# A change to a kernel

A Trainium2 kernel in raw Bass. Each change is traced through the code before it is run; then its result is given, and at the end why.

## The inputs

The reference program's inputs, by name, type and shape:

~~~text
r_items: int32 [2048]
r_users: int32 [2048]
r_history_users: int32 [2048, 100]
L0_rec_item_table: float32 [12500, 128]
L0_rec_user_table: float32 [62500, 128]
L0_rec_W1: float32 [384, 1024]
L0_rec_b1: float32 [1024]
L0_rec_g1: float32 [1024]
L0_rec_be1: float32 [1024]
L0_rec_a1: float32 [1]
L0_rec_W2: float32 [1024, 512]
L0_rec_b2: float32 [512]
L0_rec_g2: float32 [512]
L0_rec_be2: float32 [512]
L0_rec_a2: float32 [1]
L0_rec_W3: float32 [512, 1]
L0_rec_b3: float32 [1]
~~~

## The kernel

This version passes the check below. Parts that the changes do not touch are left out, as marked.

~~~python
import itertools
from contextlib import ExitStack
import concourse.bass as bass
from concourse import mybir
P = 128
F32 = mybir.dt.float32
I32 = mybir.dt.int32
ALU = mybir.AluOpType
ACT = mybir.ActivationFunctionType
AX_X = mybir.AxisListType.X
GROUP = 4
GROUPS = 4
RING = GROUP * GROUPS
# ... lines 14 to 20 stand in the diff
CHUNK = 256
FILLERS = (10, 8)
SIGNED = 6
def recommender_kernel(nc, items, users, history, item_table, user_table, W1, b1, g1, be1, a1,
                       W2, b2, g2, be2, a2, W3, b3, out):
    B, HIST = history.shape
    N_ITEM, D = item_table.shape
    N_USER = user_table.shape[0]
    D_IN, D1 = W1.shape
    D2 = W2.shape[1]
    TILES = B // P
    KX, M1, M2 = D_IN // P, D1 // P, D2 // P
# ... lines 33 to 39 stand in the diff
    Z_POOL = 1
    EARLY = 8
    LOW, HIGH = HIST // 2, HIST - MIN_SLOTS
    BINS = HIGH - LOW + 1
    LAST, LAST_ITEM = N_USER - 1, N_ITEM - 1
# ... lines 45 to 51 stand in the diff
            return ctx.enter_context(nc.sbuf_tensor(name, shape, dt))
        def sem(name):
            return ctx.enter_context(nc.semaphore(name))
        h1 = sb("h1", [P, M1, B])
        w1 = sb("w1", [P, KX, D1])
        w2 = sb("w2", [P, M1, D2])
        wide = sb("wide", [P, 4 * B])
        work = sb("work", [P, 3 * M1 * CHUNK])
        WHOSE, OUT = HIST, HIST + 2
        ROW = HIST + 4
        people = wide[:, 0:TILES * ROW].rearrange("p (t x) -> p t x", x=ROW)
        at = TILES * ROW
        own_rows = [wide[:, at + i * TILES * D:at + (i + 1) * TILES * D].rearrange("p (s d) -> p s d", d=D) for i in range(2)]
        at += 2 * TILES * D
        slot_no = wide[:, at:at + COLS]
# ... lines 67 to 82 left out
        raw = work[:, COLS:COLS + GROUP * PAIRS]
        score = work[:, COLS + GROUP * PAIRS:COLS + 2 * GROUP * PAIRS]
# ... lines 85 to 130 left out
        rows = sb("rows", [P, RING, D])
        dev_sq = rows.rearrange("p j d -> p (j d)")
        assert RING * D >= M1 * CHUNK
        prod = sb("prod", [P, GROUP, D])
# ... lines 135 to 145 left out
        both_T = sb("both_T", [P, 3 * P])
        pooled_T = sb("pooled_T", [P, P])
        ident = sb("ident", [P, P])
        mean_of1 = sb("mean_of1", [P, P])
        ones = sb("ones", [P, P])
# ... lines 151 to 156 left out
        bias3 = sb("bias3", [P, 1])
        stats1 = sb("stats1", [P, M1, TILES, 6])
# ... lines 159 to 165 stand in the diff
        shift1 = sb("shift1", [P, M1])
        scale2 = sb("scale2", [P, M2])
        shift2 = sb("shift2", [P, M2])
# ... lines 169 to 174 stand in the diff
        var2 = sb("var2", [P, TILES])
        inv2 = sb("inv2", [P, TILES])
# ... lines 177 to 179 left out
        root_dry = sb("root_dry", [P, 1])
# ... lines 181 to 183 left out
        b1c, g1c, be1c = (par[:, i * M1:(i + 1) * M1] for i in range(3))
        b2c, g2c, be2c, w3c = (par[:, 3 * M1 + i * M2:3 * M1 + (i + 1) * M2] for i in range(4))
        ps = ctx.enter_context(nc.psum_tensor("ps", [P, 8, 512], F32))
# ... lines 187 to 199 left out
        hist_sign = [ps[:, 4 + 2 * i:6 + 2 * i, :].rearrange("p a f -> p (a f)")[:, 0:n_idx // 2] for i in range(2)]
        in_bin = ps[:, 4, 0:BINS * TILES].rearrange("p (c t) -> p c t", t=TILES)
        rows_ps = ps[:, 6, 0:ROW]
        own_ps = ps[:, 7, 0:2 * D]
        filler_ps = ps[:, 7, 3 * P:4 * P]
        par_ps = ps[:, 2, 256:256 + n_par]
        pooled_ps = ps[:, 1, 0:P]
        quarter_ps = ps[:, 1, :].rearrange("p (q d) -> p q d", d=D)
        l1_ps = ps[:, 2:4, :].rearrange("p a (m b) -> p (a m) b", b=P)
        user_now = ps[:, 4, 0:D]
        turn_ps = ps[:, 5, 0:3 * P]
        l2_ps = [ps[:, 2 * i:2 * i + 2, :].rearrange("p a (m b) -> p (a m) b", b=CHUNK) for i in range(2)]
        idle_ps = ps[:, 0, 0:P]
# ... lines 213 to 218 stand in the diff
        weighted_ps = [ps[:, i, :] for i in (5, 6, 7, 1, 2)]
        RING_W = 5
# ... lines 221 to 237 left out
        dried = sem("dried")
# ... lines 239 to 253 left out
        par_ready = sem("par_ready")
# ... lines 255 to 257 left out
        slot_no_made = sem("slot_no_made")
# ... lines 259 to 265 left out
        arrived = sem("arrived")
        stream_over = sem("stream_over")
# ... lines 268 to 274 left out
        dotted = sem("dotted")
        scored = sem("scored")
# ... lines 277 to 284 stand in the diff
        pooled_kept = sem("pooled_kept")
        l1_done = sem("l1_done")
        l1_kept = sem("l1_kept")
        stats_done = sem("stats_done")
        passed = sem("passed")
        aggregated = sem("aggregated")
        bn_rooted = [sem(f"bn_rooted{n}") for n in (1, 2)]
        bn_step = [sem(f"bn_step{n}") for n in (1, 2)]
        bn_ready = [sem(f"bn_ready{n}") for n in (1, 2)]
        normed_act = sem("normed_act")
        normed_other = sem("normed_other")
        normed_first = sem("normed_first")
        col_step = sem("col_step")
        col_summed = sem("col_summed")
        avg_ready = sem("avg_ready")
# ... lines 300 to 305 stand in the diff
        rooted = sem("rooted")
        arg_ready = sem("arg_ready")
# ... lines 308 to 338 left out
        def hold(eng, semaphore, value):
            if not isinstance(value, int) or value > 0:
                eng.wait_ge(semaphore, value)
        def hold_apart(eng, semaphore, value):
            hold(eng, semaphore, value)
            if not isinstance(value, int):
                eng.sem_inc(passed, 1)
# ... lines 346 to 349 left out
        def chunk(c):
            return slice(spans[c][0], spans[c][0] + spans[c][1])
        def tiles_of(c):
            return range(spans[c][0] // P, (spans[c][0] + spans[c][1]) // P)
        def dev_of(c):
            return dev[c % 3][:, 0:M1 * spans[c][1]]
        def by_block(flat, m):
            return flat.rearrange("p (m b) -> p m b", m=m)
# ... lines 358 to 364 stand in the diff
            return sum(len(by_other(x)) for x in range(1, c + 1))
        block = ctx.enter_context(nc.Block())
        @block.sync
        def _(sp):
            for i, of in enumerate((users, items)):
                sp.dma_start(ids_raw[:, i * TILES:(i + 1) * TILES], of.rearrange("(p t) -> p t", t=TILES)).then_inc(ids_loaded[i], 16)
            for i in range(2):
                half = slice(i * M1, (i + 1) * M1)
                sp.dma_start(hist_raw.rearrange("p (t h) -> p t h", h=HIST)[:, half, :],
                             history.rearrange("(p t) h -> p t h", t=TILES)[:, half, :]).then_inc(hist_loaded[i], 16)
            sp.dma_start(last_row[:, :], user_table[LAST:LAST + 1, :].to_broadcast([P, D])).then_inc(last_loaded, 16)
            sp.dma_start(last_item[:, :], item_table[LAST_ITEM:LAST_ITEM + 1, :].to_broadcast([P, D])).then_inc(last_loaded, 16)
            at = 0
            for v, m in ((b1, M1), (g1, M1), (be1, M1), (b2, M2), (g2, M2), (be2, M2)):
                sp.dma_start(par_rows[at:at + m, :], v.rearrange("(m p) -> m p", p=P)).then_inc(par_loaded, 16)
                at += m
            sp.dma_start(par_rows[at:at + M2, :], W3.rearrange("(m p) a -> m (p a)", p=P)).then_inc(par_loaded, 16)
            for i, a in enumerate((a1, a2)):
                sp.dma_start(alphas[:, i:i + 1], a.rearrange("(a b) -> a b", a=1).to_broadcast([P, 1])).then_inc(alphas_loaded, 16)
            sp.dma_start(bias3[:, :], b3.rearrange("(a b) -> a b", a=1).to_broadcast([P, 1])).then_inc(alphas_loaded, 16)
            sp.dma_start(w1[:, :, :], W1.rearrange("(k p) n -> p k n", p=P)).then_inc(w1_loaded, 16)
# ... lines 386 to 472 left out
            def normalise(c):
                for k in by_other(c):
                    nc.gpsimd.tensor_scalar(h1[:, k, chunk(c)], h1[:, k, chunk(c)], scale1[:, k:k + 1],
                                            shift1[:, k:k + 1], ALU.mult, ALU.add).then_inc(normed_other, 1)
# ... lines 477 to 528 left out
        def _(dve):
# ... lines 530 to 696 left out
            def layer1_stats(t):
                dve.wait_ge(l1_kept, M1 * (t + 1))
                for m in range(M1):
                    nc.vector.bn_stats(stats1[:, m, t, :], h1[:, m, t * P:(t + 1) * P]).then_inc(stats_done, 1)
            def weigh(g, t, op, bound, feed=False, round_no=None):
                hold(dve, arrived, g * GROUP + GROUP)
                at = bass.ds((g & (GROUPS - 1)) * GROUP, GROUP)
                pair = bass.ds(g * GROUP + t * GROUP, GROUP)
# ... lines 705 to 710 left out
                nc.vector.tensor_reduce(raw[:, pair], prod[:, :, :], AX_X, ALU.add).then_inc(dotted, 1)
                if round_no is not None:
                    hand_top(col, sorted_before[t] + round_no)
                hold(dve, dotted, g + (t + 1))
                nc.vector.scalar_tensor_tensor(score[:, pair], slot_no[:, bass.ds(g * GROUP, GROUP)], bound, raw[:, pair],
                                               op, ALU.mult).then_inc(scored, 1)
                if round_no is not None:
                    cut_top(t + 1, sorted_before[t] + round_no)
                if feed:
# ... lines 720 to 735 stand in the diff
                if t:
                    begin.append(dve.snap(begin[t] + next_slots))
                if t and not last:
                    next_slots = slots_of(t + 1)
                g0, g1 = begin[t] >> 2 if t else 0, begin[t + 1] >> 2
                assert GROUP == 4
                if t:
                    hold(dve, scored, g0 + t)
# ... lines 744 to 772 left out
                if last:
                    for i in range(GROUPS):
                        weigh(group(i), t, ALU.is_ge, from_begin, True)
                        if i in (1, 2):
                            dve.wait_ge(stats_done, M1 * (t - 1))
                            for m in range((i - 1) * 4, i * 4):
# ... lines 779 to 786 stand in the diff
                    rounds = rounds_of(next_slots)
                    sorted_before.append(sorted_before[t] + rounds)
# ... lines 789 to 821 left out
                if t < TILES - 1:
                    weigh(g1, t, ALU.is_lt, ends_f[:, t + 1:t + 2])
# ... lines 824 to 852 stand in the diff
            for k in by_other(0):
                nc.vector.tensor_scalar(h1[:, k, chunk(0)], h1[:, k, chunk(0)], scale1[:, k:k + 1],
                                        shift1[:, k:k + 1], ALU.mult, ALU.add).then_inc(normed_first, 1)
            def center(c):
                w = spans[c][1]
                dve.wait_ge(avg_ready, c + 1)
                if c >= 3:
                    dve.wait_ge(dice_done, 2 * (c - 2))
                nc.vector.tensor_tensor(by_block(dev_of(c), M1), h1[:, :, chunk(c)],
                                        avg_ps[c % 2][:, 0:w].unsqueeze(1).to_broadcast([P, M1, w]),
                                        ALU.subtract).then_inc(dev_ready, 1)
            def halve_squares(c, first):
# ... lines 865 to 878 stand in the diff
                if first:
                    dve.wait_ge(normed_act, sum(M1 - len(by_other(x)) for x in range(c + 1)))
                    dve.wait_ge(normed_other, others(c))
                    if c > DIRECT:
                        dve.wait_ge(col_summed, c - DIRECT)
                    nc.vector.tensor_tensor(half, h1[:, 0:4, chunk(c)], h1[:, 4:8, chunk(c)], ALU.add).then_inc(col_step, 1)
                else:
                    dve.wait_ge(col_step, 2 * (c - DIRECT) + 1)
                    nc.vector.tensor_tensor(half[:, 0:2, :], half[:, 0:2, :], half[:, 2:4, :], ALU.add).then_inc(col_step, 1)
                    dve.wait_ge(col_step, 2 * (c - DIRECT) + 2)
                    if c > DIRECT:
                        dve.wait_ge(avg_ready, c)
                    nc.vector.tensor_tensor(col_sum[:, 0:w], half[:, 0, :], half[:, 1, :], ALU.add).then_inc(col_summed, 1)
            def scale(c):
                w = spans[c][1]
                dve.wait_ge(rooted, c + 1)
                m = M1 if c else M1 // 2
                for k in range(0, M1, m):
                    of = by_block(dev_of(c), M1)[:, k:k + m, :]
                    nc.vector.tensor_tensor(of, of, inv_ps[c % 2][:, 0:w].unsqueeze(1).to_broadcast([P, m, w]),
                                            ALU.mult).then_inc(arg_ready, 1)
            def mix(c):
                if c == 0:
                    dve.wait_ge(par_ready, 6)
                for half in (slice(0, 4), slice(4, M1)):
                    dve.wait_ge(gated, c + 2 if c else half.stop // 4)
                    nc.vector.scalar_tensor_tensor(h1[:, half, chunk(c)], by_block(dev_of(c), M1)[:, half, :], over[:, 0:1],
                                                   h1[:, half, chunk(c)], ALU.add, ALU.mult).then_inc(dice_done, 1)
            def count_chunk(c):
                at, users_at = stats_of(c)
# ... lines 909 to 925 stand in the diff
            for c in range(3, N_SPANS):
                halve_squares(c, True)
                if c + 1 < N_SPANS:
                    halve_blocks(c + 1, True)
                halve_squares(c, False)
                if c + 1 < N_SPANS:
                    halve_blocks(c + 1, False)
# ... lines 933 to 938 left out
            at, users_at = stats_of(N_SPANS - 1)
            for k in range(M2):
                dve.wait_ge(l2_kept, M2 * (N_SPANS - 1) + k + 1)
                nc.vector.bn_stats(stats2[:, k, at, :], h2[:, k, users_at]).then_inc(l2_stats_done, 1)
                dve.wait_ge(l2_stats_done, M2 * (N_SPANS - 2) + k + 1)
                nc.vector.bn_aggr(mv[:, k, :], stats2[:, k, :, :].rearrange("p t s -> p (t s)")).then_inc(bn_step[1], 1)
            dve.wait_ge(bn_rooted[1], 1)
            nc.vector.tensor_tensor(scale2[:, :], bn_r[:, 0:M2], g2c, ALU.mult).then_inc(bn_step[1], 1)
            dve.wait_ge(bn_step[1], M2 + 1)
# ... lines 948 to 997 left out
        def _(act):
# ... lines 999 to 1012 left out
            for i, half in enumerate(halves):
                act.wait_ge(hist_fixed, i + 1)
                nc.scalar.activation(hist_low[:, half], hist_fix[:, half], ACT.Relu, scale=-1.0,
                                     bias=half_no[:, 0:1]).then_inc(keys_low, 1)
            for i, half in enumerate(halves):
                act.wait_ge(keys_low, i + 1)
                nc.scalar.activation(people[:, i * M1:(i + 1) * M1, 0:HIST],
                                     hist_low[:, half].rearrange("p (t h) -> p t h", h=HIST), ACT.Relu, scale=-1.0,
                                     bias=last_no[:, 0:1]).then_inc(keys_fixed, 1)
# ... lines 1022 to 1030 left out
            for i in range(2):
                with act.Fori(0, more_of(act, i)) as s:
                    hold(act, own_landed[i], s * 16 + (OWN_SLOTS + 1) * 16)
                    nc.scalar.activation(own_rows[i][:, bass.ds(s + OWN_SLOTS, 1), :], next_row[:, i, :], ACT.Copy).then_inc(own_moved[i], 1)
            act.wait_ge(last_loaded, 32)
# ... lines 1036 to 1045 stand in the diff
            def scale_rows(g, t):
                if not isinstance(g, int):
                    g = act.snap(g).with_bounds(max_val=HIST * (t + 1) // GROUP - 1)
                hold(act, scored, g + (t + 1))
                hold(act, pair_summed, g + (GROUPS if t == TILES - 1 else 1))
                at = (g & (GROUPS - 1)) * (GROUP * D)
                pair = g * GROUP + t * GROUP
                if not isinstance(g, int):
                    at, pair = act.snap(at), act.snap(pair)
                for j in range(GROUP):
                    to = end_rows[:, j, :] if t == TILES - 1 else scaled[:, bass.ds(at + j * D, D)]
                    sc = nc.scalar.activation(to, rows_flat[:, bass.ds(at + j * D, D)], ACT.Copy,
                                              scale=score[:, bass.ds(pair + j, 1)])
                sc.then_inc(rows_free, 1)
            def scale_end(g, t):
                last = t == TILES - 1
                g = act.snap(g).with_bounds(max_val=HIST * (t + 1) // GROUP - 1)
                if last:
                    hold(act, pair_summed, g + GROUPS)
# ... lines 1065 to 1075 stand in the diff
                begin.append(end_of(act, t))
                g0, g1 = begin[t] >> 2 if t else 0, begin[t + 1] >> 2
# ... lines 1078 to 1080 left out
                nc.scalar.activation(last_scaled[:, :], last_row[:, :], ACT.Copy,
                                     scale=last_weight[:, 0:1]).then_inc(last_ready, 1)
                for i in range(GROUPS):
                    scale_rows(g0 + i, t)
                    if i == 0:
                        act.wait_ge(turned, t + 1)
                        n = 3 * P if t else 2 * P
                        nc.scalar.activation(both_T[:, 0:n], turn_ps[:, 0:n], ACT.Copy).then_inc(both_kept, 1)
                    elif t and i < 3:
                        keep_layer1(t - 1, 4 * i - 4)
                    elif i == 1:
                        keep_rows(1)
                with act.Fori(g0 + GROUPS, g1) as g:
# ... lines 1094 to 1099 stand in the diff
                act.wait_ge(pooled, t + 1)
                if t < TILES - 1:
# ... lines 1102 to 1114 stand in the diff
                    if k not in by_other(c):
                        nc.scalar.activation(h1[:, k, chunk(c)], h1[:, k, chunk(c)], ACT.Identity,
# ... lines 1117 to 1141 stand in the diff
                    act.wait_ge(arg_ready, c + 2 if c else k + 1)
                    of = dev_of(c)[:, k * n:(k + 1) * n]
                    nc.scalar.activation(of, of, ACT.Sigmoid).then_inc(gated, 1)
            def keep_layer2(c):
                w = spans[c][1]
                for k in range(M2):
# ... lines 1148 to 1165 stand in the diff
                keep_layer2(c - 2)
                take_root(c)
                if c + 2 < N_SPANS:
                    normalise(c + 2)
                open_gate(c)
            keep_layer2(N_SPANS - 2)
            keep_layer2(N_SPANS - 1)
            act.wait_ge(bn_step[1], M2)
            nc.scalar.activation(bn_r[:, 0:M2], mv[:, 0:M2, 1], ACT.Abs_reciprocal_sqrt, bias=bn_eps[:, 0:1]).then_inc(bn_rooted[1], 1)
            act.wait_ge(bn_ready[1], 1)
            def normalise_z(k, of):
                nc.scalar.activation(h2[:, k, of], h2[:, k, of], ACT.Identity, bias=shift2[:, k:k + 1],
                                     scale=scale2[:, k:k + 1]).then_inc(z_normed, 1)
# ... lines 1179 to 1186 left out
            nc.scalar.activation(inv2[:, 0:EARLY], var2[:, 0:EARLY], ACT.Abs_reciprocal_sqrt).then_inc(rooted2, 1)
# ... lines 1188 to 1194 left out
        def _(pe):
# ... lines 1196 to 1258 left out
            pe.sem_inc(pair_summed, GROUPS)
            def keep_busy(count):
                for _ in range(count):
                    nc.tensor.matmul(idle_ps, ident[:, :], ident[:, :], start=True, stop=True)
            def layer1_own(t, blocks):
                if blocks.start == 0:
                    pe.wait_ge(both_kept, t + 1)
                if t:
                    pe.wait_ge(l1_kept, M1 * (t - 1) + blocks.stop)
                for m in blocks:
                    for k, of in ((0, P), (2, 0)):
                        nc.tensor.matmul(l1_ps[:, m, :], w1[:, k, m * P:(m + 1) * P], both_T[:, of:of + P],
                                         start=(k == 0 and m == blocks.start), stop=False, skip_group_check=True)
            def layer1_pooled(t):
                if t == TILES - 1:
                    pe.wait_ge(pooled_kept, t + 1)
                else:
                    pe.wait_ge(both_kept, t + 2)
                for m in range(M1):
# ... lines 1278 to 1284 stand in the diff
                    g = pe.snap(g).with_bounds(max_val=HIST * (t + 1) // GROUP - 1)
                at = (g & (GROUPS - 1)) * (GROUP * D)
                if not isinstance(g, int) and t < TILES - 1:
                    at = pe.snap(at)
                hold(pe, rows_free, g + 1)
                if t == TILES - 1:
                    for j in range(GROUP):
                        mm = nc.tensor.matmul(pooled_ps, end_rows[:, j, :], ident[:, :], start=(first and j == 0), stop=False,
                                              skip_group_check=True)
                else:
                    mm = nc.tensor.matmul(ps[:, 1, :], ident[:, :], scaled[:, bass.ds(at, GROUP * D)], start=first, stop=False,
                                          skip_group_check=True)
# ... lines 1297 to 1303 stand in the diff
                else:
                    pe.wait_ge(end_scaled, t + 1)
                    mm = nc.tensor.matmul(quarter_ps, ident[:, :], end_rows[:, :, :], start=False, stop=False,
                                          skip_group_check=True)
                mm.then_inc(pooled, 1)
            for t in range(TILES):
# ... lines 1310 to 1321 left out
                if t:
                    pe.wait_ge(both_kept, t)
                    for q in range(GROUP):
                        nc.tensor.matmul(turn_ps[:, 2 * P:3 * P], quarters[:, q, :], ident[:, :], start=(q == 0), stop=(q == GROUP - 1),
                                         skip_group_check=True)
# ... lines 1327 to 1338 left out
                elif t + 2 < TILES:
                    place_keys(t + 2, 0)
                add_rows(g0 + 2, t)
                layer1_own(t, range(0, 4))
                add_rows(g0 + 3, t)
# ... lines 1344 to 1349 stand in the diff
                    place_keys(t + 2, 1)
                if t == TILES - 1:
# ... lines 1352 to 1357 left out
            pe.wait_ge(slot_no_made, 4)
            pe.wait_ge(l1_kept, M1 * TILES)
            def product(c, o):
                w = spans[c][1]
                if o == 0 and c >= 2:
                    pe.wait_ge(l2_kept, M2 * (c - 1))
                for k in range(M1):
                    if o == 0 and k % 4 == 0:
                        pe.wait_ge(dice_done, 2 * c + k // 4 + 1)
                    mm = nc.tensor.matmul(l2_ps[c % 2][:, o, 0:w], w2[:, k, o * P:(o + 1) * P], h1[:, k, chunk(c)],
                                          start=(k == 0), stop=(k == M1 - 1))
                if o % 2:
                    mm.then_inc(l2_done, 1)
            def average(c, blocks):
                w = spans[c][1]
                if c >= 2:
                    pe.wait_ge(dev_ready, c - 1)
                for k in blocks:
                    if k in by_other(c):
                        pe.wait_ge(normed_other if c else normed_first, (others(c - 1) if c else 0) + k - by_other(c).start + 1)
                    else:
                        pe.wait_ge(normed_act, sum(M1 - len(by_other(x)) for x in range(c)) + k + 1)
                    mm = nc.tensor.matmul(avg_ps[c % 2][:, 0:w], mean_of1[:, :], h1[:, k, chunk(c)],
                                          start=(k == 0), stop=(k == M1 - 1))
                if blocks.stop == M1:
                    mm.then_inc(avg_ready, 1)
            def average_sum(c):
                pe.wait_ge(dev_ready, c - 1)
# ... lines 1386 to 1415 stand in the diff
                    variance(c + 1)
                product(c, 1)
                if c + 2 < N_SPANS:
                    average_sum(c + 2)
                product(c, 2)
                product(c, 3)
# ... lines 1422 to 1504 left out
~~~

## The check

Each version is built for the chip and then run in the instruction-level simulator with its race detector on. The run must end, and the outputs must be finite and agree with the reference within bounds. A version can fail by a data race, a semaphore race, a deadlock, NaN or inf, wrong values, a read of memory that it has not written, or a refusal by the build. The simulator fills memory that was never written with NaN and refuses most reads of bytes that still belong to an earlier tile. The race detector takes semaphore waits and drains, with what follows from them, as order. Queue order serves between TensorE's matmuls and transposes, except in the row-tile case below; on another engine it does not order a compute instruction's write after an earlier compute instruction's read, whatever the distance. It also counts as data races, when nothing orders them, two engines on one PSUM bank and 32-partition quadrant, reads included; two matmuls from different row tiles of one tiling mode into one bank and quadrant; and two Pool instructions in which different Q7 cores both read or both write the same 16 partitions, the cores being counted from each operand's start partition. A wait on an engine's compute instruction covers its earlier compute instructions. Most reads of SBUF or PSUM bytes last written under another tensor's name are refused, padding included.

## Change 1, to the kernel above

~~~diff
--- before.py
+++ after.py
@@ -14,7 +14,7 @@
 MIN_SLOTS = 20
 FIRST_SLOTS = RING + 4 * GROUP
 TOP = 8
-END_PARTS = ((0, 2), (2, 1))
+END_SLOTS = GROUP - 1
 OWN_SLOTS = 5
 DICE_EPS = 0.001
 BN_EPS = 1e-05
@@ -33,7 +33,8 @@
     spans = [(0, P), (P, P)] + [(b, CHUNK) for b in range(CHUNK, B, CHUNK)]
     N_SPANS = len(spans)
     NARROW = 2
-    DIRECT = 4
+    DIRECT = 3
+    ROOT_D1 = 32.0
     QUARTER = 4 * P
     Z_DVE = 2
     FIRST = 2 * P
@@ -45,7 +46,7 @@
     SLOTS = TILES * HIST
     COLS = SLOTS + HIST + 2 * RING
     PAIRS = SLOTS // GROUP + TILES + 1
-    assert D == P and D_IN == 3 * P and B % CHUNK == 0 and TILES * P == B
+    assert ROOT_D1 * ROOT_D1 == D1 and D == P and D_IN == 3 * P and B % CHUNK == 0 and TILES * P == B
     assert CHUNK == 2 * P and N_USER % 2 == 0 and BINS * TILES <= 512 and 2 * TILES * TILES <= 512
     with ExitStack() as ctx:
         def sb(name, shape, dt=F32):
@@ -159,7 +160,6 @@
         stats2 = sb("stats2", [P, M2, N_SPANS - 1, 6])
         mv = sb("mv", [P, M1, 2])
         mv_end = sb("mv_end", [P, M1, 2])
-        bn_v = sb("bn_v", [P, M1])
         bn_r = sb("bn_r", [P, M1])
         bn_m = sb("bn_m", [P, M1])
         scale1 = sb("scale1", [P, M1])
@@ -169,6 +169,11 @@
         col_sum = sb("col_sum", [P, CHUNK])
         sq_sum = sb("sq_sum", [P, CHUNK])
         var_eps = sb("var_eps", [P, 1])
+        pivot = sb("pivot", [P, 3])
+        mean_sq = sb("mean_sq", [P, 2, P])
+        var_sum = sb("var_sum", [P, 2, P])
+        end_live = sb("end_live", [P, END_SLOTS])
+        end_score = sb("end_score", [P, END_SLOTS])
         bn_eps = sb("bn_eps", [P, 1])
         stats3 = sb("stats3", [P, TILES, 6])
         mv3 = sb("mv3", [P, TILES, 2])
@@ -213,6 +218,8 @@
         avg_ps = [ps[:, 4 + 3 * i, 0:CHUNK] for i in range(2)]
         inv_ps = [ps[:, 5, i * CHUNK:(i + 1) * CHUNK] for i in range(2)]
         var_ps = ps[:, 6, 0:CHUNK]
+        sq_ps = [ps[:, 6, c * P:(c + 1) * P] for c in range(2)]
+        pivot_ps = ps[:, 6, 2 * P:2 * P + M1]
         counted_ps = [ps[:, i, :] for i in range(3)]
         turned_ps = [ps[:, 3 + i, :] for i in range(2)]
         y_ps = ps[:, 0, 0:TILES]
@@ -277,8 +284,7 @@
         slot_scaled = sem("slot_scaled")
         rows_free = sem("rows_free")
         end_scaled = sem("end_scaled")
-        end_multiplied = sem("end_multiplied")
-        end_dotted = sem("end_dotted")
+        end_marked = sem("end_marked")
         end_scored = sem("end_scored")
         pair_summed = sem("pair_summed")
         pooled = sem("pooled")
@@ -300,6 +306,11 @@
         dev_ready = sem("dev_ready")
         squared = sem("squared")
         first_squared = sem("first_squared")
+        squares_summed = sem("squares_summed")
+        mean_squared = sem("mean_squared")
+        var_found = sem("var_found")
+        pivot_summed = sem("pivot_summed")
+        pivot_step = sem("pivot_step")
         sq_step = sem("sq_step")
         sq_summed = sem("sq_summed")
         var_ready = sem("var_ready")
@@ -358,7 +369,7 @@
         def stats_of(c):
             return () if c == 0 else (0, slice(0, CHUNK)) if c == 1 else (c - 1, chunk(c))
         def by_other(c):
-            return range(3, M1) if c == 0 else range(0, M1) if c in (2, 4) else range(5, M1) if c == 3 else range(M1 - 2, M1)
+            return range(0, M1) if c < 5 else range(M1 - 2, M1)
         def z_before(q):
             return 0 if q == 0 else 2 * (M2 - Z_DVE) if q == 1 else 2 * (M2 - Z_DVE) + M2 - Z_POOL + (q - 2) * M2
         def others(c):
@@ -720,16 +731,14 @@
                     nc.vector.tensor_copy(slot_idx[:, at], stream[:, bass.ds(g * GROUP + RING, GROUP)]).then_inc(idx_ready, 1)
             next_slots = slots_of(1)
             def weigh_end(g, t, bound):
-                for i, (j, n) in enumerate(END_PARTS):
-                    hold(dve, arrived, g * GROUP + (j + n))
-                    part = bass.ds(g * GROUP + (t * GROUP + j), n)
-                    nc.vector.tensor_tensor(prod[:, j:j + n, :], rows[:, bass.ds((g & (GROUPS - 1)) * GROUP + j, n), :],
-                                            user_now.unsqueeze(1).to_broadcast([P, n, D]), ALU.mult).then_inc(end_multiplied, 1)
-                    dve.wait_ge(end_multiplied, i + 1)
-                    nc.vector.tensor_reduce(raw[:, part], prod[:, j:j + n, :], AX_X, ALU.add).then_inc(end_dotted, 1)
-                    dve.wait_ge(end_dotted, i + 1)
-                    nc.vector.scalar_tensor_tensor(score[:, part], slot_no[:, bass.ds(g * GROUP + j, n)], bound, raw[:, part],
-                                                   ALU.is_lt, ALU.mult).then_inc(end_scored, 1)
+                nc.vector.tensor_scalar(end_live[:, :], slot_no[:, bass.ds(g * GROUP, END_SLOTS)], bound, None,
+                                        ALU.is_lt).then_inc(end_marked, 1)
+                dve.wait_ge(end_marked, 1)
+                for j in range(END_SLOTS):
+                    hold_apart(dve, arrived, g * GROUP + (j + 1))
+                    nc.vector.scalar_tensor_tensor(prod[:, j, :], rows[:, bass.ds((g & (GROUPS - 1)) * GROUP + j, 1), :].squeeze(1),
+                                                   end_live[:, j:j + 1], user_now, ALU.mult, ALU.mult,
+                                                   accum_out=end_score[:, j:j + 1]).then_inc(end_scored, 1)
             sorted_before = [first_rounds]
             for t in range(TILES):
                 last = t + 1 == TILES
@@ -779,8 +788,17 @@
                                 nc.vector.bn_aggr(mv[:, m, :], stats1[:, m, 0:t - 1, :].rearrange("p t s -> p (t s)")).then_inc(bn_step[0], 1)
                     layer1_stats(t - 1)
                     dve.wait_ge(stats_done, M1 * t)
+                    dve.wait_ge(bn_step[0], M1)
+                    nc.vector.memset(stats1[:, :, t - 2, 3], float((TILES - 2) * P)).then_inc(bn_step[0], 1)
+                    nc.vector.tensor_tensor(stats1[:, :, t - 2, 4], mv[:, :, 0], b1c, ALU.subtract).then_inc(bn_step[0], 1)
+                    nc.vector.tensor_scalar(stats1[:, :, t - 2, 5], mv[:, :, 1], float((TILES - 2) * P), None, ALU.mult).then_inc(bn_step[0], 1)
                     means = stats1[:, :, t - 1, :].rearrange("p m (h s) -> p m h s", s=3)[:, :, :, 1]
                     nc.vector.tensor_tensor(means, means, b1c.unsqueeze(2).to_broadcast([P, M1, 2]), ALU.subtract).then_inc(bn_step[0], 1)
+                    dve.wait_ge(pivot_summed, 1)
+                    nc.vector.tensor_reduce(pivot[:, 0:1], pivot_ps, AX_X, ALU.add).then_inc(pivot_step, 1)
+                    dve.wait_ge(pivot_step, 1)
+                    for i, by in enumerate((-1.0, -ROOT_D1)):
+                        nc.vector.tensor_scalar(pivot[:, 1 + i:2 + i], pivot[:, 0:1], by, None, ALU.mult).then_inc(pivot_step, 1)
                     with dve.Fori(GROUPS, g1 - g0) as r:
                         weigh(group(r), t, ALU.is_ge, from_begin, True)
                 elif t == 0:
@@ -824,29 +842,24 @@
                 else:
                     weigh_end(g1, t, ends_f[:, t + 1:t + 2])
             for m in range(M1):
-                if m % 4 == 0:
-                    dve.wait_ge(l1_done, 2 * (TILES - 1) + m // 4 + 1)
+                if m % 2 == 0:
+                    dve.wait_ge(l1_done, 2 * (TILES - 1) + m // 2 + 1)
                 nc.vector.bn_stats(stats1[:, m, TILES - 1, :], l1_ps[:, m, :]).then_inc(stats_done, 1)
+            n = M1 + 4
+            dve.wait_ge(bn_step[0], n)
+            joined = stats1.rearrange("p m t s -> p m (t s)")[:, :, (TILES - 3) * 6 + 3:TILES * 6]
             for m in range(M1):
                 dve.wait_ge(stats_done, M1 * (TILES - 1) + m + 1)
-                nc.vector.bn_aggr(mv_end[:, m, :], stats1[:, m, TILES - 2:TILES, :].rearrange("p t s -> p (t s)")).then_inc(bn_step[0], 1)
-            n = 2 * M1 + 1
-            dve.wait_ge(bn_step[0], n)
-            share = 2.0 / TILES
-            nc.vector.tensor_tensor(mv_end[:, :, 0], mv_end[:, :, 0], b1c, ALU.add).then_inc(bn_step[0], 1)
-            nc.vector.scalar_tensor_tensor(bn_v[:, :], mv[:, :, 1], float(TILES - 2) / 2, mv_end[:, :, 1], ALU.mult, ALU.add).then_inc(bn_step[0], 1)
+                nc.vector.bn_aggr(mv_end[:, m, :], joined[:, m, :]).then_inc(aggregated, 1)
+            dve.wait_ge(aggregated, M1)
+            nc.vector.tensor_tensor(bn_m[:, :], mv_end[:, :, 0], b1c, ALU.add).then_inc(bn_step[0], 1)
             dve.wait_ge(bn_step[0], n + 1)
-            nc.vector.tensor_tensor(bn_m[:, :], mv[:, :, 0], mv_end[:, :, 0], ALU.subtract).then_inc(bn_step[0], 1)
-            dve.wait_ge(bn_step[0], n + 3)
-            nc.vector.scalar_tensor_tensor(bn_r[:, :], bn_m[:, :], 1.0 - share, bn_m[:, :], ALU.mult, ALU.mult).then_inc(bn_step[0], 1)
-            nc.vector.scalar_tensor_tensor(bn_m[:, :], bn_m[:, :], 1.0 - share, mv_end[:, :, 0], ALU.mult, ALU.add).then_inc(bn_step[0], 1)
+            nc.vector.tensor_tensor(bn_m[:, :], bn_m[:, :], g1c, ALU.mult).then_inc(bn_step[0], 1)
+            dve.wait_ge(bn_rooted[0], 1)
+            dve.wait_ge(bn_step[0], n + 2)
+            nc.vector.tensor_tensor(bn_m[:, :], bn_m[:, :], bn_r[:, :], ALU.mult).then_inc(bn_step[0], 1)
+            nc.vector.tensor_tensor(scale1[:, :], bn_r[:, :], g1c, ALU.mult).then_inc(bn_step[0], 1)
             dve.wait_ge(bn_step[0], n + 4)
-            nc.vector.tensor_tensor(bn_v[:, :], bn_v[:, :], bn_r[:, :], ALU.add).then_inc(aggregated, 1)
-            dve.wait_ge(bn_rooted[0], 1)
-            nc.vector.tensor_tensor(scale1[:, :], bn_r[:, :], g1c, ALU.mult).then_inc(bn_step[0], 1)
-            dve.wait_ge(bn_step[0], n + 6)
-            nc.vector.tensor_tensor(bn_m[:, :], bn_m[:, :], scale1[:, :], ALU.mult).then_inc(bn_step[0], 1)
-            dve.wait_ge(bn_step[0], n + 7)
             nc.vector.tensor_tensor(shift1[:, :], be1c, bn_m[:, :], ALU.subtract).then_inc(bn_ready[0], 1)
             dve.wait_ge(l1_kept, M1 * TILES)
             dve.wait_ge(bn_ready[0], 1)
@@ -865,14 +878,19 @@
                 w = spans[c][1]
                 sq = by_block(dev_sq[:, 0:M1 * w], M1)
                 if first:
-                    dve.wait_ge(squared, c)
+                    dve.wait_ge(squared, c - 1)
                     nc.vector.tensor_tensor(sq[:, 0:4, :], sq[:, 0:4, :], sq[:, 4:8, :], ALU.add).then_inc(sq_step, 1)
                 else:
-                    dve.wait_ge(sq_step, 2 * c - 1)
+                    dve.wait_ge(sq_step, 2 * c - 3)
                     nc.vector.tensor_tensor(sq[:, 0:2, :], sq[:, 0:2, :], sq[:, 2:4, :], ALU.add).then_inc(sq_step, 1)
-                    dve.wait_ge(sq_step, 2 * c)
-                    dve.wait_ge(var_ready, c)
+                    dve.wait_ge(sq_step, 2 * c - 2)
+                    if c > 2:
+                        dve.wait_ge(var_ready, c - 2)
                     nc.vector.tensor_tensor(sq_sum[:, 0:w], sq[:, 0, :], sq[:, 1, :], ALU.add).then_inc(sq_summed, 1)
+            def find_variance(c):
+                dve.wait_ge(squares_summed, c + 1)
+                dve.wait_ge(mean_squared, c + 1)
+                nc.vector.tensor_tensor(var_sum[:, c, :], sq_ps[c], mean_sq[:, c, :], ALU.subtract).then_inc(var_found, 1)
             def halve_blocks(c, first):
                 w = spans[c][1]
                 half = by_block(col_tree[:, 0:4 * w], 4)
@@ -909,17 +927,19 @@
                 dve.wait_ge(l2_kept, M2 * (c + 1))
                 for k in range(M2):
                     nc.vector.bn_stats(stats2[:, k, at, :], h2[:, k, users_at]).then_inc(l2_stats_done, 1)
+            find_variance(0)
             center(0)
+            scale(0)
+            mix(0)
+            find_variance(1)
             center(1)
-            scale(0)
-            halve_squares(1, True)
-            halve_squares(1, False)
-            mix(0)
+            scale(1)
+            mix(1)
             center(2)
-            scale(1)
+            halve_blocks(3, True)
             halve_squares(2, True)
             halve_squares(2, False)
-            mix(1)
+            halve_blocks(3, False)
             scale(2)
             center(3)
             mix(2)
@@ -1036,10 +1056,11 @@
             act.wait_ge(plan_ready, 1)
             begin = [0]
             def keep_layer1(t, first):
-                act.wait_ge(l1_done, 2 * t + first // 4 + 1)
-                if t == TILES - 1:
-                    act.wait_ge(stats_done, M1 * t + first + 4)
+                if t < TILES - 1:
+                    act.wait_ge(l1_done, 2 * t + first // 4 + 1)
                 for m in range(first, first + 4):
+                    if t == TILES - 1 and m % 2 == 0:
+                        act.wait_ge(l1_done, 2 * t + m // 2 + 1)
                     nc.scalar.activation(h1[:, m, t * P:(t + 1) * P], l1_ps[:, m, :], ACT.Identity,
                                          bias=b1c[:, m:m + 1]).then_inc(l1_kept, 1)
             rows_flat = rows.rearrange("p s d -> p (s d)")
@@ -1065,11 +1086,11 @@
                 else:
                     hold(act, scored, g + (t + 1))
                 at, pair = act.snap((g & (GROUPS - 1)) * (GROUP * D)), act.snap(g * GROUP + t * GROUP)
-                for j in range(sum(n for _, n in END_PARTS) if last else GROUP):
+                for j in range(END_SLOTS if last else GROUP):
                     if last:
-                        act.wait_ge(end_scored, END_PARTS.index(max(part for part in END_PARTS if part[0] <= j)) + 1)
+                        act.wait_ge(end_scored, j + 1)
                     sc = nc.scalar.activation(end_rows[:, j, :], rows_flat[:, bass.ds(at + j * D, D)], ACT.Copy,
-                                              scale=score[:, bass.ds(pair + j, 1)])
+                                              scale=end_score[:, j:j + 1] if last else score[:, bass.ds(pair + j, 1)])
                     if last or j == GROUP - 1:
                         sc.then_inc(slot_scaled if last else end_scaled, 1)
             for t in range(TILES):
@@ -1094,6 +1115,9 @@
                     scale_rows(g, t)
                 if t + 2 < TILES:
                     keep_rows(t + 2)
+                if t == TILES - 1:
+                    act.wait_ge(dried, 1)
+                    nc.scalar.activation(root_dry[:, :], ones[:, 0:1], ACT.Abs_reciprocal_sqrt)
                 scale_end(g1, t)
                 if t == 0:
                     act.wait_ge(par_ready, 2)
@@ -1102,13 +1126,11 @@
                     nc.scalar.activation(quarters[:, :, :], quarter_ps, ACT.Copy).then_inc(pooled_kept, 1)
                 else:
                     nc.scalar.activation(pooled_T[:, :], pooled_ps, ACT.Copy).then_inc(pooled_kept, 1)
-            act.wait_ge(dried, 1)
-            nc.scalar.activation(root_dry[:, :], ones[:, 0:1], ACT.Abs_reciprocal_sqrt)
             keep_layer1(TILES - 1, 0)
             keep_layer1(TILES - 1, 4)
-            act.wait_ge(aggregated, 1)
+            act.wait_ge(aggregated, M1)
             act.wait_ge(slot_no_made, 4)
-            nc.scalar.activation(bn_r[:, :], bn_v[:, :], ACT.Abs_reciprocal_sqrt, bias=bn_eps[:, 0:1], scale=2.0 / TILES).then_inc(bn_rooted[0], 1)
+            nc.scalar.activation(bn_r[:, :], mv_end[:, :, 1], ACT.Abs_reciprocal_sqrt, bias=bn_eps[:, 0:1]).then_inc(bn_rooted[0], 1)
             act.wait_ge(bn_ready[0], 1)
             def normalise(c):
                 for k in range(M1):
@@ -1117,25 +1139,35 @@
                                              bias=shift1[:, k:k + 1], scale=scale1[:, k:k + 1]).then_inc(normed_act, 1)
             def take_root(c):
                 w = spans[c][1]
-                act.wait_ge(var_ready, c + 1)
-                if c >= 2:
+                if c < 2:
+                    act.wait_ge(var_found, c + 1)
+                else:
+                    act.wait_ge(var_ready, c - 1)
                     act.wait_ge(arg_ready, c)
-                nc.scalar.activation(inv_ps[c % 2][:, 0:w], var_ps[:, 0:w], ACT.Abs_reciprocal_sqrt,
+                nc.scalar.activation(inv_ps[c % 2][:, 0:w], var_sum[:, c, :] if c < 2 else var_ps[:, 0:w], ACT.Abs_reciprocal_sqrt,
                                      bias=var_eps[:, 0:1]).then_inc(rooted, 1)
+            def square_first(c):
+                parts = M1 // 2 if c == 0 else 1
+                for i in range(parts):
+                    at = slice(i * (M1 // parts), (i + 1) * (M1 // parts))
+                    if c == 0:
+                        act.wait_ge(normed_first, at.stop)
+                    else:
+                        act.wait_ge(normed_other, others(c))
+                    nc.scalar.activation(by_block(dev_sq[:, c * M1 * P:(c + 1) * M1 * P], M1)[:, at, :], h1[:, at, chunk(c)], ACT.Square,
+                                         bias=pivot[:, 1:2]).then_inc(first_squared, 1)
+            def square_mean(c):
+                act.wait_ge(avg_ready, c + 1)
+                nc.scalar.activation(mean_sq[:, c, :], avg_ps[c][:, 0:P], ACT.Square, bias=pivot[:, 2:3],
+                                     scale=ROOT_D1).then_inc(mean_squared, 1)
             def square(c):
-                if c > 1:
-                    act.wait_ge(sq_summed, c - 1)
-                elif c:
-                    act.wait_ge(var_ready, 1)
+                if c > 2:
+                    act.wait_ge(sq_summed, c - 2)
                 else:
-                    act.wait_ge(stream_over, 1)
+                    act.wait_ge(squares_summed, 2)
                 act.wait_ge(dev_ready, c + 1)
                 n = M1 * spans[c][1]
-                if c:
-                    nc.scalar.activation(dev_sq[:, 0:n], dev_of(c), ACT.Square).then_inc(squared, 1)
-                else:
-                    for half in (slice(0, n // 2), slice(n // 2, n)):
-                        nc.scalar.activation(dev_sq[:, half], dev_of(c)[:, half], ACT.Square).then_inc(first_squared, 1)
+                nc.scalar.activation(dev_sq[:, 0:n], dev_of(c), ACT.Square).then_inc(squared, 1)
             def open_gate(c):
                 n = M1 * spans[c][1] // (1 if c else 2)
                 for k in range(1 if c else 2):
@@ -1148,18 +1180,19 @@
                     act.wait_ge(l2_done, 2 * c + k // 2 + 1)
                     nc.scalar.activation(h2[:, k, chunk(c)], l2_ps[c % 2][:, k, 0:w], ACT.Identity,
                                          bias=b2c[:, k:k + 1], scale=rest[:, 0:1]).then_inc(l2_kept, 1)
-            normalise(0)
-            normalise(1)
-            square(0)
-            normalise(3)
+            act.wait_ge(stream_over, 1)
+            act.wait_ge(pivot_step, 3)
+            square_first(0)
+            square_mean(0)
             take_root(0)
-            square(1)
+            square_first(1)
             open_gate(0)
+            square_mean(1)
             take_root(1)
+            open_gate(1)
             square(2)
-            open_gate(1)
+            keep_layer2(0)
             take_root(2)
-            keep_layer2(0)
             open_gate(2)
             for c in range(3, N_SPANS):
                 square(c)
@@ -1278,7 +1311,7 @@
                     mm = nc.tensor.matmul(l1_ps[:, m, :], w1[:, 1, m * P:(m + 1) * P],
                                           pooled_T[:, :] if t == TILES - 1 else both_T[:, 2 * P:3 * P],
                                           start=False, stop=True, skip_group_check=True)
-                    if m % 4 == 3:
+                    if m % 4 == 3 or (t == TILES - 1 and m % 2):
                         mm.then_inc(l1_done, 1)
             def add_rows(g, t, first=False):
                 if not isinstance(g, int):
@@ -1297,7 +1330,7 @@
                 mm.then_inc(pair_summed, 1)
             def add_end(t):
                 if t == TILES - 1:
-                    for j in range(sum(n for _, n in END_PARTS)):
+                    for j in range(END_SLOTS):
                         pe.wait_ge(slot_scaled, j + 1)
                         mm = nc.tensor.matmul(pooled_ps, end_rows[:, j, :], ident[:, :], start=False, stop=False,
                                               skip_group_check=True)
@@ -1344,6 +1377,10 @@
                 if t == 0:
                     place_keys(2, 0)
                 layer1_own(t, range(4, M1))
+                if t == TILES - 1:
+                    pe.wait_ge(slot_no_made, 4)
+                    pe.wait_ge(par_ready, 1)
+                    nc.tensor.matmul(pivot_ps, mean_of1[:, :], be1c, start=True, stop=True).then_inc(pivot_summed, 1)
                 with pe.Fori(g0 + GROUPS, g1) as g:
                     add_rows(g, t)
                 if t + 2 < TILES:
@@ -1386,30 +1423,37 @@
                 pe.wait_ge(col_summed, c - DIRECT + 1)
                 nc.tensor.matmul(avg_ps[c % 2][:, 0:spans[c][1]], mean_of1[:, :], col_sum[:, 0:spans[c][1]],
                                  start=True, stop=True).then_inc(avg_ready, 1)
+            def sum_squares(c, blocks):
+                for k in blocks:
+                    if c == 0 and k % 2 == 0 or k == 0:
+                        pe.wait_ge(first_squared, k // 2 + 1 if c == 0 else M1 // 2 + 1)
+                    mm = nc.tensor.matmul(sq_ps[c], ones[:, :], dev_sq[:, (c * M1 + k) * P:(c * M1 + k + 1) * P],
+                                          start=(k == 0), stop=(k == M1 - 1))
+                if blocks.stop == M1:
+                    mm.then_inc(squares_summed, 1)
             def variance(c):
                 w = spans[c][1]
-                if c:
-                    pe.wait_ge(rooted, c)
-                    pe.wait_ge(sq_summed, c)
-                    mm = nc.tensor.matmul(var_ps[:, 0:w], ones[:, :], sq_sum[:, 0:w], start=True, stop=True)
-                else:
-                    for k in range(M1):
-                        if k % 4 == 0:
-                            pe.wait_ge(first_squared, k // 4 + 1)
-                        mm = nc.tensor.matmul(var_ps[:, 0:w], ones[:, :], dev_sq[:, k * w:(k + 1) * w],
-                                              start=(k == 0), stop=(k == M1 - 1))
-                mm.then_inc(var_ready, 1)
-            average(0, range(M1))
+                pe.wait_ge(rooted, c)
+                pe.wait_ge(sq_summed, c - 1)
+                nc.tensor.matmul(var_ps[:, 0:w], ones[:, :], sq_sum[:, 0:w], start=True, stop=True).then_inc(var_ready, 1)
+            average(0, range(0, 4))
+            sum_squares(0, range(0, 2))
+            average(0, range(4, 6))
+            sum_squares(0, range(2, 4))
+            average(0, range(6, M1))
+            sum_squares(0, range(4, M1))
             average(1, range(M1))
-            variance(0)
+            sum_squares(1, range(M1))
+            product(0, 0)
             average(2, range(M1))
-            average(3, range(M1))
-            variance(1)
-            for o in range(M2):
+            for o in range(1, M2):
                 product(0, o)
+            product(1, 0)
             variance(2)
-            for o in range(M2):
-                product(1, o)
+            product(1, 1)
+            product(1, 2)
+            average_sum(3)
+            product(1, 3)
             for c in range(2, N_SPANS):
                 product(c, 0)
                 if c + 1 < N_SPANS:
~~~

### Trace

1. Hunks in order.
 - Constants: `END_PARTS` becomes `END_SLOTS = 3`; `DIRECT` 4→3; `ROOT_D1 = 32`.
 - Buffers: `bn_v` goes; `pivot`, `mean_sq`, `var_sum`, `end_live` and `end_score` come.
 - PSUM: `sq_ps` is bank 6 columns 0-255, `pivot_ps` bank 6 columns 256-263.
 - Semaphores: `end_marked`, `squares_summed`, `mean_squared`, `var_found`, `pivot_summed`, `pivot_step` replace two `end_*` ones.
 - `by_other`: all 8 blocks for c < 5.
 - DVE: `weigh_end` uses `accum_out`; summary triples go into `stats1`; pivot; last-tile `bn_stats` waits every two blocks; new `joined` aggregation; `halve_squares` counts shifted; `find_variance`; new startup order.
 - ACT: last-tile `keep_layer1` waits on `l1_done` per two blocks and loses its `stats_done` wait; `scale_end`; early root; `square_first`, `square_mean`, new order.
 - PE: `l1_done` every odd m in the last tile; pivot matmul; `sum_squares`, `variance`, new order.

2. End slots. `end_live` is written, and `dve.wait_ge(end_marked, 1)` precedes its reads. That increment comes from a DVE instruction after the previous `tensor_reduce`, so the overwrite of `prod` is ordered too. Slots 0, 1, 2 raise `end_scored` to 3, and ACT waits j+1 for each. The only PSUM tensor input is `user_now`. No missing order here; the accumulate form is a builder matter that the lines do not decide.

3. `bn_step[0]`: eight `bn_aggr` give 8, then memset, subtract, multiply and means give 12 = M1 + 4 = `n`. The memset waits for 8, hence for the aggregates that read tiles up to TILES-3. `joined` starts at (TILES-3)*6+3 and has 3+12 = 15 values, five triples; counts are (TILES-2)*128 plus four of 64. Bias is subtracted from the first two sources, and the last tile is read from PSUM without bias, so the means match. Later waits n+1, n+2, n+4 are met by one, two and four further increments. The counts close.

4. Pivot. PE writes `pivot_ps` with `start=True`, DVE waits `pivot_summed` 1, then `pivot_step` reaches 3. ACT waits 3 before squaring, and PE writes bank 6 again only behind `first_squared`. Coverage of `be1c` by `par_ready` 1 rests on left-out lines.

5. Last-tile layer 1, PE side. The view is `l1_ps = ps[:, 2:4, :].rearrange("p a (m b) -> p (a m) b", b=P)`. A bank has 512 columns, so blocks m=0..3 are bank 2 and m=4..7 bank 3. The new increment is at `m % 4 == 3 or (t == TILES - 1 and m % 2)`. With base 2*(TILES-1), the value becomes base+1 after m=1, base+2 after m=3, base+3 after m=5, base+4 after m=7.

6. Question: can DVE read bank 2 while PE still writes it? DVE at m=0 does `dve.wait_ge(l1_done, 2 * (TILES - 1) + m // 2 + 1)`, which is base+1. That covers PE blocks 0 and 1 only. PE then issues the m=2 and m=3 matmuls into bank 2, all 128 partitions, with no wait inside `for m in range(M1)`. DVE's `bn_stats` of block 0 reads bank 2 on the same quadrants. No semaphore orders that read against the m=2 write. The old code waited at `m % 4 == 0` for an increment after m=3, a whole bank. The same happens for m=4 against m=6 in bank 3. The Trainium skill's PSUM page says a collision goes by bank and quadrant, not by address, so disjoint columns do not help.

7. Question: is ACT kept apart from DVE? The removed lines are `if t == TILES - 1: act.wait_ge(stats_done, M1 * t + first + 4)`. ACT now waits only base+1 at m=0, the same value DVE waits for, and reads `l1_ps[:, 0, :]` while DVE's `bn_stats` reads the same block. Is there another order? ACT's preceding work is `pooled_T`, then `keep_layer1`; neither waits on `stats_done` or `aggregated`, and the `aggregated` wait is after both calls. DVE waits on `l1_kept` for the last tile only after its `bn_stats`. The reads are unordered both ways, and reads by two engines on one bank and quadrant count. ACT at m=0 is also unordered with PE's m=2 write.

8. First squares and variance. PE `sum_squares(1)` waits `first_squared` 5, which ACT raises after `take_root(0)`, itself behind `var_found` 1, so DVE's read of bank 6 is finished. `variance(2)` waits `rooted` 2, behind `var_found` 2. `square_mean(0)` and `center(0)` both read bank 4, but `find_variance(0)` waits `mean_squared` 1 first; bank 7 is kept the same way with 2. The formula sum((h-p)^2) - (32*(avg-p))^2 equals the centred sum. These close.

9. `inv_ps` in bank 5: `take_root(1)` is behind `find_variance(1)`, issued after `scale(0)`. `take_root(2)` waits `var_ready` 1, behind `sq_summed` 1, behind `scale(1)`. Closed.

10. Counts: `halve_squares(2)` waits `squared` 1, `sq_step` 1 and 2; at c=3 it waits 2, 3, 4 and `var_ready` 1. `halve_blocks(3)` waits `col_step` 1 and 2, `col_summed` becomes 1, and `average_sum(3)` raises `avg_ready` to 4 for `center(3)`. `mix(1)` waits `gated` 3 and `open_gate(1)` waits `arg_ready` 3, both reached. PE's `product(1, 0)` needs `dice_done` 4 from `mix(1)`, which does not need PE past `sum_squares(1)` and `product(0, 0)`. No cycle shows in the printed lines; Pool's waits are left out.

11. Weighing: steps 6 and 7 leave three engines on banks 2 and 3 in the last tile with the bank-level waits gone. The missing order is present on every schedule and is met before the new variance work. The forecast is a report of a PSUM bank conflict on the last tile's `l1_ps`, by PE's write against `bn_stats` or by ACT's read against DVE's.

Verdict before the run: it fails with a data race (chance of passing: 4 in 100).

### Result

The version failed with a data race.

~~~text
PsumBankConflict: PSUM bank conflict (core 0): DVE READ(ps) and the earlier PE WRITE(ps) both use PSUM bank 2, partitions 0-31, and nothing orders them: the earlier instruction is PE instruction #1104 and engine DVE is only synchronized with PE instructions through #1102.
Prior Instruction I-18204 :  PE Matmult out=[dt.float32@ps_set+1408:[[4096, 128], [1, 128]]] in=[dt.float32@pooled_T_set:[[128, 128], [1, 128]], dt.float32@w1_set+1408:[[3072, 128], [1, 128]]] start_tensor_calc=False stop_tensor_calc=True tile_size=(128, 128) tile_position=(0, 0)  update:S[l1_done]++1
Current Instruction I-7235 : DVE BNStats wait:S[l1_done]>=31 out=[dt.float32@stats1_set+90:[[768, 128], [1, 6]]] in=[dt.float32@ps_set+1024:[[4096, 128], [1, 128]]]  update:S[stats_done]++1
~~~

## Trying a fix

Step 6 found it: `l1_done` >= 31 covers PE through #1102, while #1104 writes block 3 at 1408, in the bank 2 that `bn_stats` reads at 1024. Step 7's ACT reads share the fault. DVE needs whole-bank counts, and ACT must follow `stats_done` for each bank.

~~~diff
--- before.py
+++ after.py
@@ -843,6 +843,6 @@
                     weigh_end(g1, t, ends_f[:, t + 1:t + 2])
             for m in range(M1):
-                if m % 2 == 0:
-                    dve.wait_ge(l1_done, 2 * (TILES - 1) + m // 2 + 1)
+                if m % 4 == 0:
+                    dve.wait_ge(l1_done, 2 * (TILES - 1) + m // 2 + 2)
                 nc.vector.bn_stats(stats1[:, m, TILES - 1, :], l1_ps[:, m, :]).then_inc(stats_done, 1)
             n = M1 + 4
@@ -1060,6 +1060,6 @@
                     act.wait_ge(l1_done, 2 * t + first // 4 + 1)
                 for m in range(first, first + 4):
-                    if t == TILES - 1 and m % 2 == 0:
-                        act.wait_ge(l1_done, 2 * t + m // 2 + 1)
+                    if t == TILES - 1 and m == first:
+                        act.wait_ge(stats_done, M1 * t + first + 4)
                     nc.scalar.activation(h1[:, m, t * P:(t + 1) * P], l1_ps[:, m, :], ACT.Identity,
                                          bias=b1c[:, m:m + 1]).then_inc(l1_kept, 1)
~~~

DVE now waits for 32 and 34, after PE's blocks 3 and 7, and ACT enters each bank only after its four `bn_stats`, which carry PE's order with them. No cycle arises, since those statistics never wait for ACT's last `l1_kept`. The remaining risk is hidden faults: `be1c` behind `par_ready` 1, the accumulate form, the zero-valued `normed_act` wait, or Pool waits in left-out lines. Chance of passing: 80 in 100.

The patched version failed with a data race.

~~~text
RaceCondition: Single-core race (core 0)
READ(work) without proper synchronization with prior op WRITE(work) which is DVE instruction #1083, but this READ is only synchronized with DVE instructions through #1082.
Prior Instruction I-7285 : DVE TensorTensor wait:S[avg_ready]>=1 out=[dt.float32@work_set:[[6144, 128], [1, 1024]]] in=[dt.float32@h1_set:[[16384, 128], [2048, 8], [1, 128]], dt.float32@ps_set+2048:[[4096, 128], [0, 8], [1, 128]]] op=AluOpType.subtract  update:S[dev_ready]++1
Current Instruction I-7287 : DVE TensorTensor wait:S[rooted]>=1 out=[dt.float32@work_set:[[6144, 128], [1, 512]]] in=[dt.float32@work_set:[[6144, 128], [1, 512]], dt.float32@ps_set+2560:[[4096, 128], [0, 4], [1, 128]]] op=AluOpType.mult  update:S[arg_ready]++1
~~~

### A second try, on top of the first

The first fault is gone: the run passes the last tile and stops at a race it hid, in `scale(0)`. DVE #1083 is `center(0)`, the `tensor_tensor` that writes 1024 columns of `work` and raises `dev_ready`; I-7287 reads 512 of them behind `rooted` >= 1 only. Before the change `rooted` followed `var_ready`, `first_squared` and so `dev_ready`. Now `take_root(0)` waits `var_found`, raised before `center(0)`, so `rooted` says nothing of the centred data. `scale(1)` has the same gap: `rooted` 2 follows `find_variance(1)`, issued before `center(1)`. From c = 2 on, `square(c)` waits `dev_ready` and the chain to `rooted` still covers it. The repair here makes DVE wait for its own `center(c)`; `scale` is one place that serves both chunks.

~~~diff
--- before.py
+++ after.py
@@ -911,4 +911,6 @@
                 w = spans[c][1]
                 dve.wait_ge(rooted, c + 1)
+                if c < 2:
+                    dve.wait_ge(dev_ready, c + 1)
                 m = M1 if c else M1 // 2
                 for k in range(0, M1, m):
~~~

`dev_ready` is 1 after `center(0)` and 2 after `center(1)`, both earlier in DVE's own order, so the waits are met without a cycle. `mix` is ordered behind the reads of `h1` in `center` as well, through `arg_ready` and `gated`. The other DVE steps of the new startup wait on `sq_step`, `col_step` or a chain that covers them. What stays open is the `normed_act` wait for 0 and Pool's left-out waits. Chance of passing: 84 in 100.

The patched version passed the check.

The pass confirms the chain: `scale` on `dev_ready`, the last tile on whole banks. It was not run on a chip. The patch cures both faults but gives up the two-block start of `bn_stats` and of ACT's copies. `l1_done`'s increments after blocks 1 and 5 are left with no printed wait of their own. ACT's restored `stats_done` wait was never tested apart from DVE's, and the `dev_ready` waits at c = 0 and c = 1 were added together.

## Why change 1 failed

Two engines on one PSUM bank and quadrant need an order, even at disjoint columns. The check states it, and so does the Trainium skill's PSUM page. In the passing kernel the wait at `m % 4 == 0` met an increment at the end of a bank, and ACT followed `stats_done`.

The second rule is the check's: on DVE a later read of bytes that an earlier instruction wrote needs a wait, a drain or a chain of them that covers the write; queue order does not serve. The chain through the squares and `var_ready` gave `scale` that order as a side effect. The change took the first two variances off it.

The page says that a bank collision raises `PSUM_COLLISION` and mostly gives colliding readers wrong data, so a run on a chip could end in that error with wrong data if the accesses overlap in time.

The trace in hindsight. The forecast was right. Step 6 decided it with the very pair of engines and the bank. Step 7's read by ACT against DVE's is real by the code, but no run reported it; the patched version removes it with the wait for `stats_done` at M1*t + first + 4.

The trace missed one more fault, which the second run showed: `scale(0)` read what `center(0)` wrote with no wait between them that covers the write. Steps 8 and 9 followed the new startup order for PSUM banks but not for `work`. `scale(1)` had the same gap by the code, though no run reported it. The patched version waits for `dev_ready` in both. Steps 4 and 10 rested partly on left-out lines; the pass of the patched version reported nothing against them.

To carry over. When a semaphore increment is made finer so that readers start earlier, check that the count which each reader on another engine waits for covers every write to that PSUM bank and quadrant that nothing else orders against the read, not only the write of the block that is read. When a wait between readers on two engines is dropped, check whether they share a bank and quadrant and whether another chain still orders them. When a value is computed by a new route, list what the old chain of waits also ordered, an engine's own earlier writes included.
